# A change to a kernel

A Trainium2 kernel in raw Bass. Each change is traced through the code before it is run; then its result is given, and at the end why.

## The inputs

From the reference program:

~~~python
kernel_name = 'mk_decoder_preln_d1_seqx_r4_10c95d'
~~~

The reference program's inputs, by name, type and shape:

~~~text
x: float32 [16, 128, 512]
ctx_2048: float32 [16, 128, 512]
L0_attn_wq: float32 [2048, 512]
L0_attn_wk: float32 [2048, 512]
L0_attn_wv: float32 [2048, 512]
L0_attn_wo: float32 [512, 2048]
L0_attn_q_norm_w: float32 [128]
L0_attn_k_norm_w: float32 [128]
L0_attn_rope_cos: float32 [512, 64]
L0_attn_rope_sin: float32 [512, 64]
L0_xattn_w: float32 [512]
L0_xattn_u: float32 [512]
L0_ffn_gate_w: float32 [16, 512]
L0_ffn_w1: float32 [16, 704, 512]
L0_ffn_w2: float32 [16, 512, 352]
L0_ffn_shared_w1: float32 [1408, 512]
L0_ffn_shared_w2: float32 [512, 704]
~~~

## The kernel

This version passes the check below. Parts that the changes do not touch are left out, as marked.

~~~python
from contextlib import ExitStack
import concourse.bass as bass
from concourse import mybir
F32 = mybir.dt.float32
F32R = mybir.dt.float32r
I32 = mybir.dt.int32
ACT = mybir.ActivationFunctionType
ALU = mybir.AluOpType
AX = mybir.AxisListType
P = 128
B, T, D = 16, 128, 512
NH, DH = 16, 128
E, TOPK, I = 16, 6, 352
NE = E + 2
KC = D // P
HG = 2
NG = NH // HG
IP = 384
IC = IP // P
# ... lines 20 to 25 stand in the diff
QK_COLS, V_COLS = KC * 512, KC * 256
W2_AT = KC * 2 * I
NSTEP_B = NG * B
# ... lines 29 to 32 left out
def wait(eng, sem, count):
    if not isinstance(count, int) or count > 0:
        eng.wait_ge(sem, count)
# ... lines 36 to 42 stand in the diff
            return ctx.enter_context(nc.sbuf_tensor(name, shape, dt))
        def sem(name):
            return ctx.enter_context(nc.semaphore(name))
        xres = sb("xres", [P, B, D])
        w_hl = [sb("w_hi", [P, 2, WCOLS], F32R), sb("w_lo", [P, 2, WCOLS], F32R)]
        raw = sb("raw", [P, 2, PIECE])
        xT = sb("xT", [P, 2, 2, D], F32R)
        ident = sb("ident", [P, P])
        expo = sb("expo", [P, 4])
        st6 = sb("st6", [P, 2, 2, 6])
        mv = sb("mv", [P, 2, 2, 2])
        rstd = sb("rstd", [P, 2, 2])
        nmean = sb("nmean", [P, 2, 2])
        stage = sb("stage", [P, 2, 2, D], F32R)
        hT = sb("hT", [P, 2, IP], F32R)
        ssq = sb("ssq", [P, 4])
        rr = sb("rr", [P, 4])
        rk = sb("rk", [P, 2, HG])
        rden = sb("rden", [P, HG])
        hold = sb("hold", [P, 32])
        kscale = sb("kscale", [P, HG])
        def seg(name):
            return sb(name, [P, KC * 2, T + 1])
        kS, oS, a2, e2, e2v, pS, qS, wrst = (seg(n) for n in ("kS", "oS", "a2", "e2", "e2v", "pS", "qS", "wrst"))
        dE, aA, vS = (sb(n, [P, KC * 2, T]) for n in ("dE", "aA", "vS"))
        wcol = sb("wcol", [P, KC])
# ... lines 69 to 75 stand in the diff
            return early.enter_context(nc.sbuf_tensor(name, shape, dt))
        qkT = sb_early("qkT", [P, 2, 512], F32R)
        vE = sb_early("vE", [P, 2, 2, HG, 130], F32R)
# ... lines 79 to 82 left out
        xn = sb_early("xn", [P, 2, D])
        def flat(t):
            return t[:, :, :].rearrange("p a b -> p (a b)")
# ... lines 86 to 92 stand in the diff
        piece_hi, piece_lo = sem("piece_hi"), sem("piece_lo")
        stats_done, aggr_done, rstd_done, ln_done = sem("stats_done"), sem("aggr_done"), sem("rstd_done"), sem("ln_done")
        var_done, mean_done, nm_done = sem("var_done"), sem("mean_done"), sem("nm_done")
        ident_done, blanked, xg_zero = sem("ident_done"), sem("blanked"), sem("xg_zero")
        sites = []
        def wait_apart(dve, sem_, count):
            wait(dve, sem_, count)
# ... lines 100 to 102 left out
        def ln_stats(dve, k, b, slot, used=0):
            for j in range(2):
                dve.bn_stats(st6[:, slot, j, :], xres[:, b + j, :]).then_inc(stats_done, 1)
            for j in range(2):
                wait_apart(dve, stats_done, 2 * k + j + 1)
                dve.bn_aggr(mv[:, slot, j, :], st6[:, slot, j, :]).then_inc(aggr_done, 1)
            dve.wait_ge(aggr_done, 2 * k + 2)
            wait(dve, ln_done, used)
            dve.tensor_scalar(nmean[:, slot, :], mv[:, slot, :, 0], -1.0, None, ALU.mult).then_inc(mean_done, 1)
            dve.tensor_scalar(rstd[:, slot, :], mv[:, slot, :, 1], LN_EPS, None, ALU.add).then_inc(var_done, 1)
        def ln_pool(pool, k, slot):
            pool.wait_ge(var_done, k + 1)
            pool.tensor_tensor(rstd[:, slot, :], rstd[:, slot, :], expo[:, 0:2], ALU.pow).then_inc(rstd_done, 1)
            pool.wait_ge(mean_done, k + 1)
            pool.wait_ge(rstd_done, k + 1)
            pool.tensor_tensor(nmean[:, slot, :], nmean[:, slot, :], rstd[:, slot, :], ALU.mult).then_inc(nm_done, 1)
# ... lines 119 to 125 stand in the diff
                last = pe.transpose(out[:, c * P:(c + 1) * P], src(c), ident[:, :])
            last.then_inc(done, 1)
        def piece_act(act, even, par, gpar, at):
            act.wait_ge(piece_in[par], 8 * even + 16)
            act.activation(w_hl[0][:, gpar, at], raw[:, par, :], ACT.Copy).then_inc(piece_hi, 1)
# ... lines 131 to 138 left out
        ld_x0, ld_x1, ld_x, ld_c, ld_t, consts = sem("ld_x0"), sem("ld_x1"), sem("ld_x"), sem("ld_c"), sem("ld_t"), sem("consts")
        decay, gate_w = sem("decay"), sem("gate_w")
        xT_in = [sem("xT_in0"), sem("xT_in1")]
        trA, hiA, loA, stA, tabs = sem("trA"), sem("hiA"), sem("loA"), sem("stA"), sem("tabs")
# ... lines 143 to 151 left out
        with nc.Block() as block:
            @block.sync
            def _(sp):
                xt = x.rearrange("b t d -> t b d")
                for at, done in ((slice(0, 2), ld_x0), (slice(2, 4), ld_x1), (slice(4, B), ld_x)):
                    sp.dma_start(xres[:, at, :], xt[:, at, :]).then_inc(done, 16)
                for par in range(2):
                    sp.dma_start(raw[:, par, :], weights[par]).then_inc(piece_in[par], 16)
                for dst, src in ((cos_in, cos), (sin_in, sin), (qw_in, qw), (kw_in, kw)):
                    sp.dma_start(dst, src.partition_broadcast(P)).then_inc(ld_t, 16)
                for dst, src in ((wcol[:, :], wkv_w), (ucol[:, :], wkv_u), (flat(gate), gateT)):
                    sp.dma_start(dst, src).then_inc(ld_c, 16)
# ... lines 164 to 264 left out
        (qk_done, s_done, ot_done, v_done, wo_done, pv_done, t_done, sq_done, th_done, ex_done, oT_hi, p_hi,
         v_hi, qkT_hi, k_out, ss_done, oT_lo, p_lo, v_lo, acc_done, rden_done, on_done, qkT_lo,
         mask_done, ms_done, pw_done, rms_done, rot_done) = (sem(n) for n in (
# ... lines 268 to 272 left out
        v_in = sem("v_in")
        LN_W, LN_LAST = NQ, 2 * NQ - 1
        heads = lambda ap: ap.rearrange("p (h n) -> p h n", h=HG)
        def attention(eng, step):
# ... lines 277 to 286 left out
            with eng.Fori(0, NSTEP_B - 4 * B + 1, 2 * B) as base:
                group(base, 0, False)
                group(base + B, 1, False)
            group(NSTEP_B - 2 * B, 0, False)
            group(NSTEP_B - B, 1, True)
        with nc.Block() as block:
            @block.sync
            def _(sp):
                def step(s, par, b, first, fw, bw, front, mid, back, tail):
# ... lines 296 to 301 left out
                        sp.dma_start(flat_tile(xT[:, par, :, :]), xT_att[b]).then_inc(xT_in[par], 16)
                    wait(sp, piece_lo, B + s - 1)
                    sp.dma_start(raw[:, par, :], weights[s + B]).then_inc(piece_in[par], 16)
                    if isinstance(s, int) and s == 0:
                        sp.wait_ge(blanked, 1)
                    sp.dma_start(xg[bass.ds(s * P, P), :], blank).then_inc(xg_zero, 16)
                attention(sp, step)
                sp.wait_ge(xg_zero, 16 * NSTEP_B)
                sp.dma_start(vS[:, :, :].rearrange("p a t -> p (a t)"), ctxT[0]).then_inc(v_in, 16)
            @block.tensor
            def _(pe):
                def step(s, par, b, first, fw, bw, front, mid, back, tail):
                    if front:
                        if isinstance(b, int) and b == 0:
# ... lines 316 to 353 left out
                    if front:
                        wait(pe, v_hi, s)
                        wait(pe, v_lo, s)
# ... lines 357 to 380 left out
            def _(act):
                def step(s, par, b, first, fw, bw, front, mid, back, tail):
# ... lines 383 to 397 left out
                    if mid:
                        act.wait_ge(s_done, s)
                        act.wait_ge(rms_done, s)
                        for h in range(HG):
                            act.activation(th[:, h * T:(h + 1) * T], S_[:, h * T:(h + 1) * T], ACT.Tanh,
                                           scale=rk[:, 1 - par, h:h + 1]).then_inc(th_done, 1)
# ... lines 404 to 410 left out
            def _(dve):
                def step(s, par, b, first, fw, bw, front, mid, back, tail):
# ... lines 413 to 431 left out
                    if back:
# ... lines 433 to 436 left out
                        dve.tensor_tensor(heads(on), av[:, :, 0:DH],
                                          rden[:, :].unsqueeze(2).to_broadcast([P, HG, DH]),
                                          ALU.mult).then_inc(on_done, 1)
                    if front:
                        dve.wait_ge(pw_done, s + 1)
                        dve.wait_ge(k_out, s + 1)
                        for h in range(HG):
                            at = first * (HG * DH // B) + h * DH
                            dve.scalar_tensor_tensor(out=rot[:, h * DH:(h + 1) * DH],
                                                     in0=bank[par][:, h * DH:(h + 1) * DH], scalar=rr[:, h:h + 1],
                                                     in1=rope[:, bass.ds(at, DH)], op0=ALU.mult,
                                                     op1=ALU.mult).then_inc(rot_done, 1)
# ... lines 449 to 460 left out
                dve.tensor_tensor(cos_in, cos_in, cos_in, ALU.mult).then_inc(tabs, 1)
                dve.tensor_tensor(sin_in, sin_in, sin_in, ALU.mult).then_inc(tabs, 1)
                dve.tensor_tensor(qw_in, qw_in, kw_in, ALU.mult).then_inc(tabs, 1)
                dve.wait_ge(tabs, 3)
                dve.tensor_tensor(cos_in, cos_in, sin_in, ALU.add).then_inc(tabs, 1)
# ... lines 466 to 469 left out
                for two in range(2):
                    dve.tensor_tensor(factors[:, :, :, two], squares,
                                      norms[:, :, two].unsqueeze(1).to_broadcast([P, NH, DH // 2]),
                                      ALU.mult).then_inc(tabs, 1)
# ... lines 474 to 476 left out
            def _(pool):
                def step(s, par, b, first, fw, bw, front, mid, back, tail):
                    if front:
                        pool.wait_ge(ms_done, s + 1)
                        pool.tensor_tensor(rr[:, :], rr[:, :], expo[:, :], ALU.pow).then_inc(pw_done, 1)
                        wait(pool, th_done, 2 * s - 2)
                        pool.wait_ge(pw_done, s + 1)
                        pool.tensor_tensor(rk[:, par, :], rr[:, HG:4], kscale[:, :], ALU.mult).then_inc(rms_done, 1)
                        piece_pool(pool, s + B, par, 1 - fw, bass.ds(b * PIECE, PIECE))
                    if mid:
                        pool.wait_ge(ex_done, s)
                        pool.tensor_tensor(heads(ex), heads(ex), mask[:, :, :], ALU.mult).then_inc(mask_done, 1)
# ... lines 489 to 499 stand in the diff
        sign = sb("sign", [1, E])
        nblk, cumb, base = sb("nblk", [P, E]), sb("cumb", [P, E]), sb("base", [P, E])
        w_at, w_need = (flat(a2)[0:1, D + 224 + h * NTAB:D + 224 + (h + 1) * NTAB].bitcast(I32) for h in range(2))
        freed = sb("freed", [1, E], I32)
        def quarter(t, n):
            return flat(t)[:, n * B * E:(n + 1) * B * E].rearrange("p (x y) -> p x y", y=E)
        gt, eq, rank, run = (quarter(aA, n) for n in range(4))
        order, slot, totT, cumT = (quarter(vS, n) for n in range(4))
        runT, pick0 = quarter(dE, 2), quarter(dE, 3)
        pick = [pick0, gt]
        more = rank
        exp_of, par_of, kept = (
            flat(t)[0:1, NTAB * E // 2:NTAB * E // 2 + NTAB] for t in (kS, oS, pS))
        at_f = flat(a2)[0:1, D:D + NTAB]
        (consW, trK, kT_in, o_scan, d2_done, e2a_done, d_done, emin, amin, a2_done, e2_done, aA_done, dE_done,
         e2v_done, ev_done, pscan, qscan, pm_done, qm_done, num_done, den_done, rec_done, y_done, trY,
         res_done, trX, hiW, loW, stW, lg_done, lg_in) = (
             sem(n) for n in (
# ... lines 518 to 521 left out
        fT_in = [sem("fT_in0"), sem("fT_in1")]
        g_done, u_done, ht_done, yF_done, tg_done, a1_done, hid_done, hT_hi, hT_lo, added, stored = (
            sem(n) for n in ("g_done", "u_done", "ht_done", "yF_done", "tg_done", "a1_done", "hid_done", "hT_hi",
# ... lines 525 to 537 left out
        def second(pe, bw, out):
            n = 0
            for c in range(IC):
                for a, w in TERMS:
                    at = W2_AT + c * D
                    last = pe.matmul(out[:, :], hT[:, a, c * P:(c + 1) * P], w_hl[w][:, bw, at:at + D],
# ... lines 544 to 546 left out
        def hidden_transposes(pe, out):
            for c in range(IC):
                last = pe.transpose(out[:, c * P:(c + 1) * P], hid[:, c * P:(c + 1) * P], ident[:, :])
            last.then_inc(ht_done, 1)
        def gate_out(act, src):
            act.activation(tg, src[:, 0:I], ACT.Tanh, scale=0.5).then_inc(tg_done, 1)
        def hidden_hi(act, src):
            act.activation(hT[:, 0, :], src[:, 0:IP], ACT.Copy).then_inc(hT_hi, 1)
        def hidden_lo(dve, src):
            dve.tensor_tensor(hT[:, 1, :], src[:, 0:IP], hT[:, 0, :].bitcast(F32), ALU.subtract).then_inc(hT_lo, 1)
# ... lines 557 to 564 stand in the diff
        def mixed_pairs(eng, step):
            step(-1, True, False, False, False, False, False)
            step(0, True, True, False, False, False, False)
# ... lines 568 to 574 left out
        EARLY = 2 * (NQ - 2)
# ... lines 576 to 579 left out
        with nc.Block() as block:
            @block.sync
            def _(sp):
                def step(q, front, mid, back, routed, tail, rest):
                    if tail:
                        sp.wait_ge(stW, 32 * q - 32)
                        for i in range(2):
# ... lines 587 to 589 left out
                            wait(sp, u_done, s - 1)
                            sp.dma_start(flat_tile(xT[:, i, :, :]), xT_ffn[s]).then_inc(fT_in[i], 16)
                    if isinstance(q, int) and q == NQ:
                        sp.wait_ge(stW, 32 * (NQ - 1))
                        sp.wait_ge(u_done, EARLY - 1)
                        sp.dma_start(flat_tile(xT[:, 0, :, :]), xT_ffn[EARLY]).then_inc(fT_in[0], 16)
# ... lines 596 to 663 left out
            def _(act):
                def step(q, front, mid, back, routed, tail, rest):
# ... lines 666 to 676 left out
                    if mid:
                        act.wait_ge(d2_done, q + 1)
                        for c in range(KC):
                            at = slice(2 * c, 2 * c + 2)
                            act.activation(a2[:, at, 1:T + 1], a2[:, at, 1:T + 1], ACT.Exp,
                                           bias=wcol[:, c:c + 1]).then_inc(a2_done, 1)
# ... lines 683 to 751 left out
            def _(dve):
# ... lines 753 to 757 left out
                def step(q, front, mid, back, routed, tail, rest):
# ... lines 759 to 787 left out
                    if mid:
# ... lines 789 to 794 left out
                        dve.tensor_tensor(qS[:, :, 0:T], qS[:, :, 0:T], aA[:, :, :], ALU.mult).then_inc(qm_done, 1)
                        dve.wait_ge(dE_done, q + 1)
                        dve.wait_ge(qm_done, q + 1)
                        dve.tensor_tensor(qS[:, :, 0:T], qS[:, :, 0:T], dE[:, :, :], ALU.add).then_inc(den_done, 1)
# ... lines 799 to 804 left out
                    if mid:
                        dve.wait_ge(den_done, q + 1)
                        dve.reciprocal(qS[:, :, 0:T], qS[:, :, 0:T]).then_inc(rec_done, 1)
# ... lines 808 to 824 left out
                    if mid:
                        dve.wait_ge(rec_done, q + 1)
                        dve.wait_ge(num_done, q + 1)
                        dve.tensor_tensor(vS[:, :, :], pS[:, :, 0:T], qS[:, :, 0:T], ALU.mult).then_inc(y_done, 1)
                mixed_pairs(dve, step)
        (mx_done, lgs_done, ex16, sm_done, rs_done, pr_done, m8_done, gt_done, eq_done, cnt_done, run_done,
         rank_done, left_done, sel_done, selg_done) = (
             sem(n) for n in ("mx_done", "lgs_done", "ex16", "sm_done", "rs_done", "pr_done", "m8_done", "gt_done",
                              "eq_done", "cnt_done", "run_done", "rank_done", "left_done", "sel_done", "selg_done"))
        tables, sums_done, place, pick_done, picked, tab, table_out = (
            sem(n) for n in ("tables", "sums_done", "place", "pick_done", "picked", "tab", "table_out"))
# ... lines 836 to 849 stand in the diff
            dve.reduce_max(mx[:, :], lg[:, :, :], AX.X).then_inc(mx_done, 1)
            dve.wait_ge(run_done, 1)
            dve.memset(run[:, :, 0:1], 0.0).then_inc(run_done, 1)
            dve.wait_ge(mx_done, 1)
            dve.tensor_tensor(lg[:, :, :], lg[:, :, :], over(mx[:, :]), ALU.subtract).then_inc(lgs_done, 1)
            dve.wait_ge(ex16, 1)
            dve.reduce_sum(sm[:, :], pr[:, :, :], AX.X).then_inc(sm_done, 1)
# ... lines 857 to 859 left out
            dve.tensor_tensor(pr[:, :, :], pr[:, :, :], over(rsm[:, :]), ALU.mult).then_inc(pr_done, 1)
            dve.wait_ge(pr_done, 1)
            for b in range(B):
                dve.max(m8[:, b, :], pr[:, b, :]).then_inc(m8_done, 1)
            sixth = m8[:, :, TOPK - 1]
            dve.wait_ge(m8_done, B)
            dve.tensor_tensor(gt[:, :, :], pr[:, :, :], over(sixth), ALU.is_gt).then_inc(gt_done, 1)
            dve.tensor_tensor(eq[:, :, :], pr[:, :, :], over(sixth), ALU.is_equal).then_inc(eq_done, 1)
            dve.wait_ge(gt_done, 1)
            dve.reduce_sum(cnt[:, :], gt[:, :, :], AX.X).then_inc(cnt_done, 1)
            dve.wait_ge(eq_done, 1)
            dve.wait_ge(run_done, 2)
            dve.tensor_tensor_scan(flat(rank), flat(run), flat(eq), 0.0, ALU.mult, ALU.add).then_inc(rank_done, 1)
            dve.wait_ge(rank_done, 1)
            dve.wait_ge(cnt_done, 1)
            dve.tensor_tensor(rank[:, :, :], rank[:, :, :], over(cnt[:, :]), ALU.add).then_inc(left_done, 1)
            dve.wait_ge(left_done, 1)
            dve.scalar_tensor_tensor(out=eq[:, :, :], in0=rank[:, :, :], scalar=TOPK + 0.5, in1=eq[:, :, :],
                                     op0=ALU.is_lt, op1=ALU.mult).then_inc(sel_done, 1)
            dve.wait_ge(sel_done, 1)
            dve.tensor_tensor(eq[:, :, :], eq[:, :, :], gt[:, :, :], ALU.add).then_inc(selg_done, 1)
        def places(dve):
            dve.wait_ge(selg_done, 1)
            dve.tensor_tensor_scan(flat(order), flat(run), flat(eq), 0.0, ALU.mult, ALU.add).then_inc(place, 1)
# ... lines 884 to 887 left out
            dve.tensor_tensor(order[:, :, :], order[:, :, :], eq[:, :, :], ALU.mult).then_inc(place, 1)
            dve.wait_ge(tables, 1)
            dve.wait_ge(place, 2)
            dve.tensor_tensor_scan(flat(cumT), flat(runT), flat(totT), 0.0, ALU.mult, ALU.add).then_inc(place, 1)
# ... lines 892 to 894 left out
            dve.tensor_tensor(more[:, :, :], cumT[:, :, B - 1].unsqueeze(2).to_broadcast([P, E, E]),
                              lim_f[:, :].unsqueeze(1).to_broadcast([P, E, E]), ALU.is_gt).then_inc(place, 1)
            dve.wait_ge(place, 6)
            dve.reduce_sum(nblk[:, :], more[:, :, :], AX.X).then_inc(place, 1)
            dve.wait_ge(place, 7)
            dve.tensor_tensor_scan(cumb[:, :], ones[:, 0:E], nblk[:, :], 0.0, ALU.mult, ALU.add).then_inc(place, 1)
            dve.tensor_tensor(slot[:, :, :], totT[:, :, :].rearrange("p e b -> p b e"),
                              counts[:, 0:B * E].rearrange("p (b e) -> p b e", b=B), ALU.add).then_inc(place, 1)
            dve.wait_ge(place, 8)
            dve.tensor_tensor(base[:, :], cumb[:, :], nblk[:, :], ALU.subtract).then_inc(place, 1)
            dve.wait_ge(place, 10)
            dve.tensor_scalar(base[:, :], base[:, :], float(P), None, ALU.mult).then_inc(place, 1)
            dve.wait_ge(place, 11)
            dve.tensor_tensor(slot[:, :, :], slot[:, :, :], base[:, :].unsqueeze(1).to_broadcast([P, B, E]),
                              ALU.add).then_inc(place, 1)
            dve.wait_ge(place, 12)
            for k in range(TOPK):
                if k > 1:
                    dve.wait_ge(picked, k - 1)
                dve.scalar_tensor_tensor(out=pick[k % 2][:, :, :], in0=order[:, :, :], scalar=k + 1.0,
                                         in1=slot[:, :, :], op0=ALU.is_equal, op1=ALU.mult).then_inc(pick_done, 1)
                dve.wait_ge(pick_done, k + 1)
# ... lines 917 to 929 stand in the diff
            past, past2 = ([flat(t)[0:1, 0:NTAB // 2 * E].rearrange("p (i e) -> p i e", e=E) for t in pair]
                           for pair in ((kS, oS), (pS, qS)))
            dve.tensor_scalar(freed[:, :], cumb[0:1, :], float(NSH), None, ALU.add).then_inc(table_out, 1)
            dve.wait_ge(tables, 5)
            for h in range(2):
                part = slice(h * (NTAB // 2), (h + 1) * (NTAB // 2))
                dve.tensor_tensor(past[h], by_i(at_f[:, part]), by_e(cumb[0:1, :]), ALU.is_ge).then_inc(tab, 1)
                dve.wait_ge(tab, 4 * h + 1)
                dve.reduce_sum(exp_of[:, part], past[h], AX.X).then_inc(tab, 1)
                dve.tensor_tensor(past2[h], past[h], by_e(sign[:, :]), ALU.mult).then_inc(tab, 1)
                dve.wait_ge(tab, 4 * h + 3)
                dve.reduce_sum(par_of[:, part], past2[h], AX.X).then_inc(tab, 1)
            dve.wait_ge(tab, 8)
            dve.tensor_scalar(w_at, par_of, float(WCOLS), None, ALU.mult).then_inc(table_out, 1)
# ... lines 944 to 949 stand in the diff
            for b in range(EARLY, NSH):
                step(b, b % 2, b % B, b // B, (b - 1) // B, True, b > EARLY)
            step(NSH, 0, 0, 0, 1, False, True)
        def sparse(eng, step):
            step(0, 0, True, True, True, False)
            with eng.Fori(1, NBLK - 3, 2) as i:
                step(i, 1, True, True, True, True)
                step(eng.snap(i + 1), 0, True, True, True, True)
            step(NBLK - 2, 1, True, True, False, True)
            step(NBLK - 1, 0, True, False, False, True)
            step(NBLK, 1, False, False, False, True)
        with nc.Block() as block:
            @block.sync
            def _(sp):
                def step(s, par, b, fw, bw, front, back):
                    if not front:
                        return
                    if s < B:
                        if s < EARLY + 2:
                            sp.wait_ge(piece_lo, PF + s - 1)
                        else:
                            sp.wait_ge(lo_dve, s - EARLY - 1)
                    elif s < B + 2:
                        sp.wait_ge(lo_dve, s - EARLY - 1)
# ... lines 974 to 976 left out
                    if s == EARLY:
# ... lines 978 to 982 left out
                with sp.Fori(PIECES // 2, E * PIECES // 2) as t:
                    for par in range(2):
# ... lines 985 to 991 stand in the diff
            def _(pe):
                def step(s, par, b, fw, bw, front, back):
                    if front:
                        if s == B:
                            pe.wait_ge(piece_hi, s + PF)
                            pe.wait_ge(piece_lo, EARLY + PF)
                            pe.wait_ge(lo_dve, B - EARLY)
# ... lines 999 to 1003 left out
                    if s == EARLY + 2:
                        pe.wait_ge(selg_done, 1)
                        pe.wait_ge(tables, 3)
                        pe.matmul(counts[:, 0:B * E], tri, flat(eq), start=True, stop=True)
                        pe.matmul(counts[:, B * E:2 * B * E], ones, flat(eq), start=True, stop=True)\
# ... lines 1009 to 1036 left out
                def block_step(i, par, front, nxt, load, back):
# ... lines 1038 to 1044 left out
                    if back:
                        pe.wait_ge(hid_done, NSH + i)
# ... lines 1047 to 1052 left out
                    if back:
                        last_at = pe.value_load(w_at[0:1, bass.ds(i - 1, 1)], min_val=0, max_val=WCOLS)
                        pe.wait_ge(hT_hi, NSH + i)
                        pe.wait_ge(hT_lo, NSH + i)
                        second_at(last_at, YF[1 - par])
                pe.wait_ge(table_out, 3)
# ... lines 1059 to 1062 left out
            def _(act):
                def step(s, par, b, fw, bw, front, back):
# ... lines 1065 to 1067 left out
                    if front:
                        act.wait_ge(g_done, s + 1)
                        wait(act, a1_done, s)
                        gate_out(act, GATE[par])
                        act.wait_ge(u_done, s + 1)
                        piece_act(act, s + PF - par, par, 1 - fw, bass.ds(b * PIECE, PIECE))
                act.wait_ge(lgs_done, 1)
                act.activation(pr[:, :, :], lg[:, :, :], ACT.Exp).then_inc(ex16, 1)
# ... lines 1076 to 1083 stand in the diff
                        hidden_hi(act, HT_)
                    if front:
                        act.wait_ge(g_done, NSH + i + 1)
                        act.wait_ge(a1_done, NSH + i)
# ... lines 1088 to 1097 stand in the diff
                            act.wait_ge(y_st[1 - par], 8 * (i - 1 - (1 - par)))
                        act.activation(ysb[1 - par], YF[1 - par][:, :], ACT.Copy).then_inc(y_out, 1)
                        act.wait_ge(y_out, i)
                        act.dma_start(yg[bass.ds((i - 1) * P, P), :], ysb[1 - par]).then_inc(y_st[1 - par], 16)
                act.wait_ge(scattered, 16 * TOPK * B)
                act.wait_ge(u_done, NSH)
# ... lines 1104 to 1110 stand in the diff
                pool.memset(flat(runT), 1.0).then_inc(zeroed, 1)
                pool.memset(ones, 1.0).then_inc(zeroed, 1)
                pool.iota(lim_i[:, :], [[P, E]], base=0, channel_multiplier=0).then_inc(zeroed, 1)
                pool.iota(at_i[:, :], [[1, NTAB]], base=0, channel_multiplier=0).then_inc(zeroed, 1)
                pool.memset(sign[:, :], 1.0).then_inc(zeroed, 1)
                pool.wait_ge(zeroed, 5)
                pool.memset(runT[:, :, 0:1], 0.0).then_inc(tables, 1)
                pool.tensor_copy(lim_f[:, :], lim_i[:, :]).then_inc(tables, 1)
                pool.affine_select(out=tri, in_=ones, compare_op=ALU.is_ge, fill=0.0, base=-1,
                                   pattern=[[1, P]], channel_multiplier=-1).then_inc(tables, 1)
                pool.memset(sign[:, :].rearrange("p (e two) -> p e two", two=2)[:, :, 1], -1.0).then_inc(tables, 1)
                pool.tensor_copy(at_f, at_i[:, :]).then_inc(tables, 1)
                pool.wait_ge(xg_zero, 16 * NSTEP_B)
                for k in range(TOPK):
                    pool.wait_ge(picked, k + 1)
                    for b in range(B):
                        pool.indirect_dma_start(out=xg[:, :], out_offset=bass.IndirectOffsetOnAxis(
                            ap=slot_i[:, k, b:b + 1], axis=0), in_=xnB[:, b, :], in_offset=None)\
                            .then_inc(scattered, 16)
                pool.wait_ge(w_ready, PIECES)
# ... lines 1131 to 1142 stand in the diff
                        pool.wait_ge(piece_in[c % 2], 8 * (PF + B + t - c % 2) + 16)
                        pool.tensor_copy(w_hl[0][:, e % 2, at], raw[:, c % 2, :]).then_inc(w_hi_pool, 1)
# ... lines 1145 to 1160 stand in the diff
                    dve.wait_ge(piece_hi, PF + s + 1)
                    dve.tensor_tensor(w_hl[1][:, gpar, b * PIECE:(b + 1) * PIECE], raw[:, par, :],
                                      w_hl[0][:, gpar, b * PIECE:(b + 1) * PIECE].bitcast(F32),
                                      ALU.subtract).then_inc(lo_dve if s < B else w_ready, 1)
                def step(s, par, b, fw, bw, front, back):
# ... lines 1166 to 1168 left out
                    if front:
                        dve.wait_ge(tg_done, s + 1)
                        gated(dve, GATE[par])
                        dve.wait_ge(u_done, s + 1)
                        dve.wait_ge(a1_done, s + 1)
                        wait(dve, ht_done, s)
# ... lines 1175 to 1182 stand in the diff
                        dve.wait_ge(yF_done, s)
                        add_up(dve, (s - 1) % B, YF[1 - par])
                    if front:
# ... lines 1186 to 1191 left out
                def block_step(i, par, front, nxt, load_, back):
                    if back:
                        dve.wait_ge(hT_hi, NSH + i)
# ... lines 1195 to 1198 left out
                    if front:
                        dve.wait_ge(tg_done, NSH + i + 1)
                        gated(dve, GATE[par])
# ... lines 1202 to 1218 stand in the diff
    from concourse.bass_utils import run_bass_kernel_spmd
    a = {k: np.asarray(v) for k, v in inputs.items()}
    nc = bacc.Bacc("TRN2", target_bir_lowering=False, num_devices=1)
# ... lines 1222 to 1224 left out
    for g in range(NG):
        r = slice(g * HG * DH, (g + 1) * HG * DH)
        qk = np.concatenate([a["L0_attn_wq"][r].T, a["L0_attn_wk"][r].T], axis=1)
        used = [chunks(qk), chunks(a["L0_attn_wv"][r].T), chunks(a["L0_attn_wo"][:, r].T)]
        pad = WCOLS - sum(u.shape[1] for u in used)
        groups.append(np.concatenate(used + [np.zeros((P, pad), np.float32)], axis=1))
    ups, downs = [], []
    sw1, sw2 = a["L0_ffn_shared_w1"], a["L0_ffn_shared_w2"]
    for h in range(2):
        ups.append(np.concatenate([sw1[h * I:(h + 1) * I], sw1[(2 + h) * I:(3 + h) * I]], axis=0))
        downs.append(sw2[:, h * I:(h + 1) * I])
# ... lines 1236 to 1262 left out
~~~

## The check

Each version is built for the chip and then run in the instruction-level simulator with its race detector on. The run must end, and the outputs must be finite and agree with the reference within bounds. A version can fail by a data race, a semaphore race, a deadlock, NaN or inf, wrong values, a read of memory that it has not written, or a refusal by the build. The simulator fills memory that was never written with NaN and refuses most reads of bytes that still belong to an earlier tile. The race detector takes semaphore waits and drains, with what follows from them, as order. Queue order serves between TensorE's matmuls and transposes, except in the row-tile case below; on another engine it does not order a compute instruction's write after an earlier compute instruction's read, whatever the distance. It also counts as data races, when nothing orders them, two engines on one PSUM bank and 32-partition quadrant, reads included; two matmuls from different row tiles of one tiling mode into one bank and quadrant; and two Pool instructions in which different Q7 cores both read or both write the same 16 partitions, the cores being counted from each operand's start partition. A wait on an engine's compute instruction covers its earlier compute instructions. Most reads of SBUF or PSUM bytes last written under another tensor's name are refused, padding included.

## Change 1, to the kernel above

~~~diff
--- before.py
+++ after.py
@@ -20,6 +20,7 @@
 NQ = B // 2
 NBLK = (B * T * TOPK + E * (P - 1)) // P
 NTAB = NBLK + 1
+DW = D + E
 NSH = (NE - E) * B
 WCOLS = KC * 2 * I + IC * D
 PIECE = WCOLS // B
@@ -36,7 +37,7 @@
 def build(nc, x, ctxT, weights, qw, kw, cos, sin, wkv_w, wkv_u, gateT, out):
     xT_att = nc.dram_tensor("xT_att", (B, P, 2 * D), F32, kind="Internal").ap()
     xT_ffn = nc.dram_tensor("xT_ffn", (B, P, 2 * D), F32, kind="Internal").ap()
-    xg = nc.dram_tensor("xg", (NSTEP_B * P, D), F32, kind="Internal").ap()
+    xg = nc.dram_tensor("xg", (NSTEP_B * P, DW), F32, kind="Internal").ap()
     yg = nc.dram_tensor("yg", (NBLK * P, D), F32, kind="Internal").ap()
     with ExitStack() as ctx:
         def sb(name, shape, dt=F32):
@@ -69,7 +70,7 @@
         ucol = sb("ucol", [P, KC])
         gate = sb("gate", [P, KC, E])
         gate_hl = sb("gate_hl", [P, 2, KC, E], F32R)
-        lg, pr = sb("lg", [P, B, E]), sb("pr", [P, B, E])
+        lg = sb("lg", [P, B, E])
         mx, sm, rsm, cnt = (sb(n, [P, B]) for n in ("mx", "sm", "rsm", "cnt"))
         early = ctx.enter_context(ExitStack())
         def sb_early(name, shape, dt=F32):
@@ -86,7 +87,7 @@
         sq, rot = flat(a2)[:, 0:512], flat(e2)[:, 0:512]
         th, ex, on = flat(e2v)[:, 0:256], flat(pS)[:, 0:256], flat(qS)[:, 0:256]
         cos_in, sin_in = flat(kS)[:, 0:NH * DH // 2], flat(oS)[:, 0:NH * DH // 2]
-        blank = flat(aA)[:, D:2 * D]
+        blank = flat(aA)[:, 2 * D - DW:2 * D]
         qw_in, kw_in = flat(dE)[:, 0:DH], flat(aA)[:, 0:DH]
         bank = [ctx.enter_context(nc.psum_tensor(f"bank{i}", [P, 512], F32)) for i in range(8)]
         piece_in = [sem("piece_in0"), sem("piece_in1")]
@@ -119,7 +120,7 @@
         def ln_norm(act, k, b, slot, to):
             act.wait_ge(nm_done, k + 1)
             for j in range(2):
-                act.activation(to[:, j, :], xres[:, b + j, :], ACT.Identity, bias=nmean[:, slot, j:j + 1],
+                act.activation(to[:, j, 0:D], xres[:, b + j, :], ACT.Identity, bias=nmean[:, slot, j:j + 1],
                                scale=rstd[:, slot, j:j + 1]).then_inc(ln_done, 1)
         def transposes(pe, out, src, done):
             for c in range(KC):
@@ -489,11 +490,14 @@
                 attention(pool, step)
                 ln_pool(pool, LN_W, 0)
         early.close()
-        xnB = sb("xnB", [P, B, D])
+        xnB = sb("xnB", [P, B, DW])
+        pr = xnB[:, :, D:DW]
         tg, a1, hid = sb("tg", [P, I])[:, :], sb("a1", [P, I])[:, :], sb("hid", [P, IP])[:, :]
         tri, ones = flat(e2)[:, D:D + P], flat(e2)[:, D + P:D + 2 * P]
         m8 = flat(e2)[:, D + 2 * P:D + 3 * P].rearrange("p (b n) -> p b n", b=B)
-        comb = flat(e2)[:, D + 3 * P:D + 3 * P + TOPK * B].rearrange("p (k b) -> p k b", k=TOPK)
+        w_col = flat(e2)[0:1, D + 3 * P:D + 3 * P + NTAB].bitcast(I32)
+        cc = sb("cc", [P, 2])
+        st_need, by_par = sb("st_need", [1, 2, E], I32), sb("by_par", [1, 2, E])
         slot_i = flat(a2)[:, D + P:D + P + TOPK * B].rearrange("p (k b) -> p k b", k=TOPK).bitcast(I32)
         at_i = sb("at_i", [1, NTAB], I32)
         lim_i, lim_f = sb("lim_i", [P, E], I32), sb("lim_f", [P, E])
@@ -557,8 +561,8 @@
         def gated(dve, src):
             dve.scalar_tensor_tensor(out=a1, in0=tg, scalar=1.0, in1=src[:, 0:I], op0=ALU.add,
                                      op1=ALU.mult).then_inc(a1_done, 1)
-        def hidden(dve, s, src):
-            dve.scalar_tensor_tensor(out=hid[:, 0:I], in0=src[:, 0:I], scalar=0.5,
+        def hidden(dve, s, src, share=0.5):
+            dve.scalar_tensor_tensor(out=hid[:, 0:I], in0=src[:, 0:I], scalar=share,
                                      in1=a1, op0=ALU.mult, op1=ALU.mult).then_inc(hid_done, 1)
         def add_up(dve, tile, src):
             dve.tensor_tensor(xres[:, tile, :], xres[:, tile, :], src[:, :], ALU.add).then_inc(added, 1)
@@ -836,14 +840,12 @@
         scattered, lo_dve, w_ready, w_hi_pool = sem("scattered"), sem("lo_dve"), sem("w_ready"), sem("w_hi_pool")
         x_in, y_st = [sem("x_in0"), sem("x_in1")], [sem("y_st0"), sem("y_st1")]
         trS, xs_hi, xs_lo, y_out = sem("trS"), sem("xs_hi"), sem("xs_lo"), sem("y_out")
-        NGB = 12
-        g_in = [sem(f"g_in{i}") for i in range(NGB)]
-        summed, zeroed = sem("summed"), sem("zeroed")
+        g_in = [sem(f"g_in{b}") for b in range(B)]
+        cc_done, zeroed, hold_done, stored_by = sem("cc_done"), sem("zeroed"), sem("hold_done"), sem("stored_by")
         counts = bank[7]
-        held = sb("held", [P, 2])
+        held = sb("held", [P, 16])
         xin = xnB
         ysb = [flat(a2)[:, 0:D], flat(e2)[:, 0:D]]
-        rows = [flat(t)[:, h * D:(h + 1) * D] for t in (kS, oS, e2v, pS, qS, wrst) for h in range(2)]
         def routing(dve):
             over = lambda t: t.unsqueeze(2).to_broadcast([P, B, E])
             dve.memset(flat(run), 1.0).then_inc(run_done, 1)
@@ -917,13 +919,6 @@
                 dve.reduce_sum((mx, sm)[k % 2][:, :], pick[k % 2][:, :, :], AX.X).then_inc(place, 1)
                 dve.wait_ge(place, 13 + k)
                 dve.tensor_copy(slot_i[:, k, :], (mx, sm)[k % 2][:, :]).then_inc(picked, 1)
-        def shares(dve):
-            for k in range(TOPK):
-                dve.wait_ge(picked, TOPK + max(k - 1, 0))
-                dve.scalar_tensor_tensor(out=pick[k % 2][:, :, :], in0=order[:, :, :], scalar=k + 1.0,
-                                         in1=pr[:, :, :], op0=ALU.is_equal, op1=ALU.mult).then_inc(pick_done, 1)
-                dve.wait_ge(pick_done, TOPK + k + 1)
-                dve.reduce_sum(comb[:, k, :], pick[k % 2][:, :, :], AX.X).then_inc(picked, 1)
         def block_table(dve):
             by_e = lambda t: t.unsqueeze(1).to_broadcast([1, NTAB // 2, E])
             by_i = lambda t: t.unsqueeze(2).to_broadcast([1, NTAB // 2, E])
@@ -944,6 +939,20 @@
             dve.tensor_scalar(kept, exp_of, E - 1.0, None, ALU.min).then_inc(tab, 1)
             dve.wait_ge(tab, 9)
             dve.tensor_scalar(w_need, kept, float(B), float(B), ALU.mult, ALU.add).then_inc(table_out, 1)
+            dve.tensor_scalar(w_col, kept, float(D), None, ALU.add).then_inc(table_out, 1)
+            halves = at_f.rearrange("p (v two) -> p v two", two=2)
+            for h in range(2):
+                dve.wait_ge(tab, 8 + h)
+                dve.tensor_tensor(past2[h].rearrange("p i e -> p (i e)").rearrange("p (e v) -> p e v", e=E),
+                                  cumb[0:1, :].unsqueeze(2).to_broadcast([1, E, NTAB // 2]),
+                                  halves[:, :, 1 - h].unsqueeze(1).to_broadcast([1, E, NTAB // 2]),
+                                  ALU.is_ge).then_inc(stored_by, 1)
+                dve.wait_ge(stored_by, 3 * h + 1)
+                dve.reduce_sum(by_par[:, h, :], past2[h].rearrange("p i e -> p (i e)")
+                               .rearrange("p (e v) -> p e v", e=E), AX.X).then_inc(stored_by, 1)
+                dve.wait_ge(stored_by, 3 * h + 2)
+                dve.tensor_scalar(st_need[:, h, :], by_par[:, h, :], 16.0, -16.0 * h, ALU.mult, ALU.add)\
+                    .then_inc(stored_by, 1)
         GATE, UP, HT_, YF, TX_ = bank[0:2], bank[2:4], bank[4], bank[5:7], bank[7]
         PIECES = B
         def shared(eng, step):
@@ -985,7 +994,7 @@
                         sp.wait_ge(w_ready, 2 * t + par - 1)
                         sp.dma_start(raw[:, par, :], weights[2 * t + (PF + B + par)]).then_inc(piece_in[par], 16)
                 for b in range(B):
-                    sp.wait_ge(summed, TOPK * (b + 1))
+                    sp.wait_ge(g_in[b], 16 * TOPK)
                     sp.dma_start(out[b], xres[:, b, :]).then_inc(stored, 16)
                 sp.wait_ge(stored, 16 * B)
             @block.tensor
@@ -1076,8 +1085,11 @@
                 shared(act, step)
                 def load(i, par):
                     act.dma_start(xin[:, par, :], xg[bass.ds(i * P, P), :]).then_inc(x_in[par], 16)
-                def split_hi(par):
+                def split_hi(i, par):
                     act.activation(xT[:, par, 0, :], TX_[:, :], ACT.Copy).then_inc(xs_hi, 1)
+                    col = act.value_load(w_col[0:1, bass.ds(i, 1)], min_val=D, max_val=DW - 1)
+                    act.activation(cc[:, par:par + 1], xin[:, par, bass.ds(col, 1)], ACT.Copy, scale=0.5)\
+                        .then_inc(cc_done, 1)
                 def block_step(i, par, front, nxt, load_, back):
                     if back:
                         act.wait_ge(ht_done, NSH + i)
@@ -1088,10 +1100,11 @@
                         gate_out(act, GATE[par])
                     if load_:
                         act.wait_ge(trS, i + 1)
+                        act.wait_ge(cc_done, i + 1)
                         load(i + 2, par)
                     if nxt:
                         act.wait_ge(trS, i + 2)
-                        split_hi(1 - par)
+                        split_hi(i + 1, 1 - par)
                     if back:
                         act.wait_ge(yF_done, NSH + i)
                         if not (isinstance(i, int) and i < 3):
@@ -1104,7 +1117,8 @@
                 for par in range(2):
                     load(par, par)
                 act.wait_ge(trS, 1)
-                split_hi(0)
+                act.wait_ge(table_out, 4)
+                split_hi(0, 0)
                 sparse(act, block_step)
             @block.gpsimd
             def _(pool):
@@ -1131,12 +1145,27 @@
                 pool.wait_ge(table_out, 1)
                 pool.memset(held[:, :], 0.0).then_inc(zeroed, 1)
                 pool.wait_ge(zeroed, 6)
+                pool.wait_ge(added, NSH)
+                pool.wait_ge(stored_by, 6)
+                def gather_add(k):
+                    e = min(E - TOPK + k, E - 1)
+                    for h in range(2):
+                        pool.wait_ge(y_st[h], pool.value_load(st_need[0:1, h, e:e + 1], min_val=16,
+                                                              max_val=16 * ((NBLK + 1) // 2)))
+                        pool.tensor_tensor(held[:, 2 + 2 * k + h:3 + 2 * k + h], held[:, 0:1], held[:, 0:1], ALU.mult)\
+                            .then_inc(hold_done, 1)
+                    pool.wait_ge(hold_done, 2 * k + 2)
+                    for b in range(B):
+                        wait(pool, g_in[b], 16 * k)
+                        pool.indirect_dma_start(out=xres[:, b, :], out_offset=None, in_=yg[:, :],
+                                                in_offset=bass.IndirectOffsetOnAxis(ap=slot_i[:, k, b:b + 1], axis=0),
+                                                compute_op=ALU.add).then_inc(g_in[b], 16)
                 for e in range(1, E):
                     if e == 1:
                         pool.wait_ge(yF_done, NSH)
                     else:
                         pool.wait_ge(yF_done, pool.value_load(freed[0:1, e - 2:e - 1], min_val=NSH, max_val=NSH + NBLK))
-                    pool.tensor_tensor(held[:, :], held[:, :], held[:, :], ALU.mult).then_inc(zeroed, 1)
+                    pool.tensor_tensor(held[:, 14:15], held[:, 0:1], held[:, 1:2], ALU.mult).then_inc(zeroed, 1)
                     for c in range(PIECES):
                         t = e * PIECES + c
                         at = slice(c * PIECE, (c + 1) * PIECE)
@@ -1145,16 +1174,10 @@
                         pool.wait_ge(w_hi_pool, t - PIECES + 1)
                         pool.tensor_tensor(w_hl[1][:, e % 2, at], raw[:, c % 2, :],
                                            w_hl[0][:, e % 2, at].bitcast(F32), ALU.subtract).then_inc(w_ready, 1)
-                pool.wait_ge(y_st[0], 16 * ((NBLK + 1) // 2))
-                pool.wait_ge(y_st[1], 16 * (NBLK // 2))
-                for b in range(B):
-                    for k in range(TOPK):
-                        n = b * TOPK + k
-                        if n >= NGB:
-                            pool.wait_ge(summed, n - NGB + 1)
-                        pool.indirect_dma_start(out=rows[n % NGB], out_offset=None, in_=yg[:, :],
-                                                in_offset=bass.IndirectOffsetOnAxis(ap=slot_i[:, k, b:b + 1], axis=0))\
-                            .then_inc(g_in[n % NGB], 16)
+                    if e >= E - 4:
+                        gather_add(e - (E - 4))
+                gather_add(4)
+                gather_add(5)
             @block.vector
             def _(dve):
                 def piece_dve(s, par, gpar, b):
@@ -1175,8 +1198,6 @@
                         hidden(dve, s, UP[par])
                     if s == EARLY + 2:
                         places(dve)
-                    if s == EARLY + 4:
-                        shares(dve)
                     if s == EARLY + 6:
                         block_table(dve)
                     if back:
@@ -1202,17 +1223,11 @@
                         dve.wait_ge(u_done, NSH + i + 1)
                         dve.wait_ge(a1_done, NSH + i + 1)
                         dve.wait_ge(ht_done, NSH + i)
-                        hidden(dve, i, UP[par])
+                        dve.wait_ge(cc_done, i + 1)
+                        hidden(dve, i, UP[par], cc[:, par:par + 1])
                 dve.wait_ge(xs_hi, 1)
                 split_lo(0)
                 sparse(dve, block_step)
-                for b in range(B):
-                    for k in range(TOPK):
-                        n = b * TOPK + k
-                        dve.wait_ge(g_in[n % NGB], 16 * (n // NGB) + 16)
-                        wait(dve, summed, n if k else 0)
-                        dve.scalar_tensor_tensor(out=xres[:, b, :], in0=rows[n % NGB], scalar=comb[:, k, b:b + 1],
-                                                 in1=xres[:, b, :], op0=ALU.mult, op1=ALU.add).then_inc(summed, 1)
 def kernel(**inputs):
     import numpy as np
     import concourse.bacc as bacc
~~~

### Trace

1. The diff, in order.
   - `DW = D + E` = 528. `xg` rows become 528 wide.
   - `pr` stops being its own tensor.
   - `blank` becomes `flat(aA)[:, 496:1024]`.
   - `ln_norm` writes `to[:, j, 0:D]`.
   - `xnB` is [P,16,528] and `pr` is its columns 512:528. `comb` goes; `w_col` takes e2 896:1008 on partition 0. `cc`, `st_need` and `by_par` are new.
   - `hidden` takes `share`.
   - Semaphores: 16 `g_in`, `cc_done`, `hold_done`, `stored_by`; `summed` goes. `held` has 16 columns; `rows` goes.
   - `shares` goes; `block_table` gains `w_col` and `st_need`.
   - SP waits on `g_in[b]` for the output.
   - ACT fills `cc` in `split_hi` and waits on `cc_done` before a reload.
   - Pool gains `gather_add`, which accumulates into `xres`.
   - DVE drops its final loop and scales `hidden` by `cc`.

2. Constants. NBLK = (12288 + 2032)//128 = 111, NTAB = 112, NSTEP_B = 128, NSH = 32, EARLY = 12, E = 16, TOPK = 6.

3. `blank`: aA holds 8·128 = 1024 columns, so 496:1024 is in range and 528 wide. `kw_in` is aA 0:128, apart from it. The memset behind `blanked` is left out; it is taken by the name `blank`. SP waits `xg_zero` 16·128 at the end of that block, before aA is reused later. Closed on the printed lines.

4. `pr` as a view of `xnB`. Is it written before the scatter reads it, and under the same name? `act.activation(pr[:, :, :], lg...)` writes, DVE normalises with `pr_done`, and `picked` follows on DVE through `selg_done` and `place`. Pool waits `picked, k + 1` before `in_=xnB[:, b, :]`. Columns 0:512 come from the mixed phase. The row width 528 equals `xg`'s. The later `load` into `xin[:, par, :]` follows `act.wait_ge(scattered, 16 * TOPK * B)`, so the DVE reads of `pr` are over. Closed.

5. Space: `xnB` grows by 16·16·4 = 1024 bytes, and `pr` gives back 1024. `cc` 8, `st_need` 128, `by_par` 128, `held` +56: about 320 bytes net. Growth is small. Semaphores rise by six.

6. `w_col`: `kept` + 512, in 512..527. e2 has 1032 columns; tri 512:640, ones 640:768, m8 768:896, w_col 896:1008, and `ysb[1]` is 0:512. There is no overlap. It is written after `dve.wait_ge(tab, 9)`. `table_out` counts freed 1, w_at 2, w_need 3, w_col 4, all on the DVE, so PE's wait for 3 still names w_need. ACT waits 4 before `split_hi(0, 0)`. Closed.

7. `st_need`. `past2[h]` is pS or qS 0:896, while `kept` is pS 896:1008. Is it overwritten while still read? Its last reader is the `par_of` reduce, tab 4 or 8; `tab, 8 + h` is waited. Reshaped to [1,16,56], with both operands broadcast to the same shape.
   - h=0: odd j in 1..111 with cumb ≥ j counts even blocks below cumb; for cumb = 5 it is 1,3,5 → 3 (blocks 0, 2, 4).
   - h=1: even j from 0, so 0,2,4 → 3, and 16·3 − 16 = 32, two blocks (1, 3). Right.
   - Waits 1, 2 and 4, 5 match increments 1..6. Pool waits `stored_by, 6`.

8. Which expert bounds pick k? `order` numbers the selected experts in index order. The (k+1)-th of six has at most index 10 + k, since 5 − k follow it. `e = min(E - TOPK + k, E - 1)` gives 10..15. cumb is inclusive. So the wait covers every row that pick k can name. The register bound min 16 would need cumb[10] ≥ 2; eleven experts over 12288 assignments are far above that on ordinary routing.

9. Does `y_st[h] >= 16n` mean n stores landed? The DMA page of the Trainium skill warns that two DMAs in flight on one semaphore can fill a count. For block j of parity p, ACT waits `8 * (i - 1 - (1 - par))` = 8(j − p), all earlier stores of that parity, before rewriting ysb. For j = 4 that is 32, two stores. One is in flight per semaphore, so the count is exact. Closed.

10. Gathers beside later stores: `in_=yg[:, :]` is named whole, while ACT may still be storing later blocks. The indices reach only rows of blocks covered in step 8. Would the whole range count as accessed? The scatters name `xg[:, :]` whole, 96 of them with no waits between, and pass; this favours the actual rows, but it is not proof. This stays as a risk of B, or of G for unwritten rows.

11. Accumulation into `xres[:, b, :]`. The skill's DMA page allows accumulate only from GpSimd, which is the issuer, and warns that overlapping accumulates lose additions. `wait(pool, g_in[b], 16 * k)` orders k after k−1: k=0 none, k=3 waits 48, k=5 waits 80. Each partition's destination is named once. The earlier writer is `add_up`: 32 steps, and `pool.wait_ge(added, NSH)` covers them. SP waits 96 before `out[b]`. Closed.

12. `held`: memset is `zeroed` 6, waited. Columns 2+2k+h run 2..13, and the weight loop uses 14. Column 14 rewrites are separated by `pool.wait_ge(w_hi_pool, ...)`, whose increments come from later Pool instructions. The reads of column 0 use the same partitions per core. `hold_done` reaches 2k+2 before the gathers. Closed.

13. Deadlock? After e=12 Pool waits for expert 10, whose weights were converted two rounds earlier; after e=15 for expert 13, then 14 and 15, all weights being ready. The next conversion already needs `freed[e - 2]`, e.g. e=13 needs cumb[11], a later block than cumb[10]. The early `added` wait depends on DVE's shared steps, which need nothing from the conversion loop. No cycle.

14. `cc`. `split_hi(i, par)` reads `xin[:, par, ds(col,1)]`; the load landed because `trS` of that block came from PE transposes of xin, whose own load wait is among lines left out, as it was for the data. Reload: `act.wait_ge(cc_done, i + 1)` before `load(i + 2, par)`. Counts: the call for 0 gives 1, and step i's nxt gives i+2; i=0, 1, …, 109 reach 111. DVE waits `cc_done, i + 1`, last 111.
    Is `cc[:, 1-par]` overwritten while block i−1 is read? ACT at step i first waits `ht_done, NSH + i`, which PE gives after `hid_done, NSH + i`, so hidden(i−1) is over. Closed.

15. Values: cc = 0.5·pr at the block's expert; hid = up·cc·a1, and the second matmul is linear, so yg is already weighted. Padding rows of xg are zero in the weight column too. A [P,1] fp32 pointer scalar at partition 0 with a PSUM in0 and SBUF in1 is legal.

16. Removed waits. `picked` ends at 6, and printed waits need at most 6. The full `y_st` drain is gone, so unused blocks above cumb[15] may still be storing to yg when the output finishes; nothing reads those rows. Whether the block's end objects is not shown.

17. Weighing. No certain fault was found. The riskiest access is the gather from `yg` during later stores, closed by the `st_need` waits with the index bound of step 8, provided that actual rows are checked. The forecast is a pass; behind it come B through the whole-range view of `yg`, then a refusal of a new operand.

Verdict before the run: it passes the check (chance of passing: 71 in 100).

### Result

The version failed with a semaphore race.

~~~text
SemaphoreRace: The program ends on core 0 but no engine of the core is ordered after these semaphore increments. Wait for each on core 0 before the program ends (a plain Pool drain also waits for Pool's own DMAs):
  semaphore $230 y_st0: Activation (I-9116) (incremented it to 896)
  semaphore $231 y_st1: Activation (I-9109) (incremented it to 880)
~~~

## Trying a fix

Step 16 noted the deleted drain. ACT increments `y_st0` by 16 for 56 even blocks, reaching 896, and `y_st1` for 55 odd blocks, reaching 880. The `st_need` waits may stop earlier. Pool, where the drain stood, must wait for both full counts after `gather_add(5)`.

~~~diff
--- before.py
+++ after.py
@@ -1179,4 +1179,6 @@
                 gather_add(4)
                 gather_add(5)
+                for h in range(2):
+                    pool.wait_ge(y_st[h], 16 * ((NBLK + 1 - h) // 2))
             @block.vector
             def _(dve):
~~~

The two waits ask for 16·56 = 896 and 16·55 = 880, exactly the totals in the message, so Pool is ordered after every store into `yg`. ACT's stores wait for nothing that follows on Pool, so no cycle arises, and no memory or semaphore is added. The remaining risk is a fault reported only after this one, such as wrong values from the weights or the gathers; the run reached its end, which weighs against a deadlock. Chance of passing: 88 in 100.

The patched version passed the check.

The run confirms that the two waits in Pool remove the semaphore race, and no second fault followed; the patched version was not run on a chip. The patch cures the fault and gives up no part of the change, since the last gathers are issued before the waits. "Pool, where the drain stood, must wait" is too strong: the message asks for any engine of the core, so SP could wait after `stored`.

## Why change 1 failed

The deciding rule comes from the message: some engine must be ordered after each DMA's semaphore increment before the program ends. Before the change Pool's two full `y_st` waits, ahead of its gathers, gave that order.

On a chip the output does not depend on the late rows, since step 8's bound keeps the gathers off them. Whether increments that land after the end do harm there is unclear.

The trace in hindsight. Step 16 had the place: "The full `y_st` drain is gone, so unused blocks above cumb[15] may still be storing to yg when the output finishes; nothing reads those rows." It then left it as "Whether the block's end objects is not shown", and step 17 dropped it and wrote "No certain fault was found".

The assumption was that an increment matters only if its data is read. The kernel itself ends with `sp.wait_ge(stored, 16 * B)`, which no later printed line needs for data. Listing the last waiter of `y_st` would have shown ACT stopping one store short on each parity and Pool stopping at cumb[15], which need not be 111.

Step 9's count of earlier stores is right, but it proves the reuse of `ysb`, not the final store. Step 10's risks, a race with later stores and a read of unwritten rows, did not show: the patched version leaves `yg` and the gathers as they were, and the check accepts them. Step 10's "with no waits between" is false as written: `pool.wait_ge(picked, k + 1)` stands before each 16 scatters, though no wait there is on `scattered`.

To carry over. When a change removes a wait for the full count of a semaphore that DMAs raise, or narrows it to the part a reader needs, recompute the semaphore's final value and find a wait (for Pool's own DMAs a plain Pool drain serves too) that orders some engine of the core after the last increments before the program ends, even where nobody reads the data.
